# A change to a kernel

A Trainium2 kernel in Tile for eight cores. Each change is traced through the code before it is run; then its result is given, and at the end why.

## The inputs

From the reference program:

~~~python
kernel_name = 'mk_decoder_postln_d1_seqx_r2_c605c0'
~~~

The reference program's inputs, by name, type and shape, before any split over the cores:

~~~text
x: bfloat16 [8, 512, 512]
ctx_1024: bfloat16 [8, 120, 512]
L0_attn_Wq: bfloat16 [512, 512]
L0_attn_Wk: bfloat16 [512, 512]
L0_attn_Wv: bfloat16 [512, 512]
L0_attn_Wo: bfloat16 [512, 512]
L0_attn_bo: bfloat16 [512]
L0_xattn_Wq: bfloat16 [512, 512]
L0_xattn_bq: bfloat16 [512]
L0_xattn_Wk: bfloat16 [512, 512]
L0_xattn_bk: bfloat16 [512]
L0_xattn_Wv: bfloat16 [512, 512]
L0_xattn_bv: bfloat16 [512]
L0_xattn_Wo: bfloat16 [512, 512]
L0_xattn_bo: bfloat16 [512]
L0_ffn_Wq: bfloat16 [512, 512]
L0_ffn_keys: bfloat16 [4, 128, 2, 64]
L0_ffn_down_embed: bfloat16 [8192, 512]
L0_ffn_up_embed: bfloat16 [8192, 512]
L0_ffn_Wg: bfloat16 [2048, 512]
L0_ffn_Wu: bfloat16 [2048, 512]
L0_ffn_Wd: bfloat16 [512, 2048]
~~~

## The kernel

This version passes the check below.

~~~python
import numpy as np
import ml_dtypes
import concourse.bass as bass
import concourse.tile as tile
from concourse import mybir
BF = mybir.dt.bfloat16
F32 = mybir.dt.float32
U32 = mybir.dt.uint32
ACT = mybir.ActivationFunctionType
ALU = mybir.AluOpType
AX = mybir.AxisListType
N_CORES = 8
EPS = 1e-5
NG = 8
PLAN = [((0, 18), (18, 44), (66, 30), (62, 40)), ((8, 37), (45, 50), (105, 30), (106, 40)),
        ((35, 45), (85, 50), (145, 30), (150, 38)), ((75, 50), (130, 50), (180, 20), (190, 38))]
def input_shard_spec():
    cores = ("core_a", "core_b", "hbm")
    spec = {"x": (cores, None, None), "ctx_1024": (cores, None, None), "L0_ffn_Wd": (None, cores)}
    for n in ("L0_attn_Wq", "L0_attn_Wk", "L0_attn_Wv", "L0_attn_Wo", "L0_xattn_Wq", "L0_xattn_Wk", "L0_xattn_Wv",
              "L0_xattn_Wo", "L0_ffn_Wq", "L0_ffn_Wg", "L0_ffn_Wu"):
        spec[n] = (cores, None) if n in ("L0_ffn_Wg", "L0_ffn_Wu") else (("core_a", "core_b"), "hbm")
    return spec
def _consts():
    bf = ml_dtypes.bfloat16
    p = np.arange(128)
    ident = np.eye(128, dtype=np.float32)
    rotT = np.zeros((128, 128), np.float32)
    for j in range(64):
        rotT[2 * j + 1, 2 * j] = -1.0
        rotT[2 * j, 2 * j + 1] = 1.0
    sel = np.zeros((128, 4, 128), np.float32)
    for g in range(4):
        for c in range(4):
            sel[32 * g + c, c, :] = 1.0
    keep = np.where(p[None, :] >= p[:, None], 3.0e38, 0.0).astype(np.float32)
    inv = 1.0 / 10000.0 ** (np.arange(0, 32, 2, dtype=np.float32) / 32.0)
    ang = np.arange(512, dtype=np.float32)[None, :] * inv[(p % 32) // 2][:, None]
    cs = np.cos(ang).astype(np.float32)
    sn = np.sin(ang).astype(np.float32)
    mneg = np.where(p[:, None] >= p[None, :], 0.0, -320000.0).astype(np.float32)
    io8 = np.tile(np.arange(8, dtype=np.float32)[None, :], (128, 1))
    cb = np.concatenate([ident, rotT, sel.reshape(128, 512), keep, cs, mneg], axis=1).astype(bf)
    cf = np.concatenate([sn, io8], axis=1).astype(np.float32)
    return cb, cf
def kernel(tc: tile.TileContext, ins: dict, outs: list) -> None:
    nc = tc.nc
    V, S, G, T = nc.vector, nc.scalar, nc.gpsimd, nc.tensor
    out = outs[0]
    x_d = ins["x"][0]
    ctx_d = ins["ctx_1024"][0]
    cb_np, cf_np = _consts()
    cb_d = nc.inline_tensor(cb_np, "const_b")
    cf_d = nc.inline_tensor(cf_np, "const_f")
    from contextlib import ExitStack
    es = ExitStack()
    with es:
        const = es.enter_context(tc.sbuf_pool(name="const", bufs=1))
        wpool = es.enter_context(tc.sbuf_pool(name="w", bufs=1))
        work = es.enter_context(tc.sbuf_pool(name="work", bufs=2))
        ps_s = es.enter_context(tc.psum_pool(name="ps_s", bufs=4))
        ps_c = es.enter_context(tc.psum_pool(name="ps_c", bufs=2))
        ps_m = es.enter_context(tc.psum_pool(name="ps_m", bufs=1))
        ps_y = es.enter_context(tc.psum_pool(name="ps_y", bufs=1))
        dram = es.enter_context(tc.tile_pool(name="dram", bufs=1, space=bass.MemoryType.DRAM))
        table = dram.tile([8192, 1024], BF, name="table")
        stage_cm = tc.sbuf_pool(name="stage", bufs=1)
        stage = stage_cm.__enter__()
        GROUP = [list(range(8))]
        idt = const.tile([128, 128], BF, name="idt")
        nc.sync.dma_start(out=idt[:], in_=cb_d[:, 0:128])
        n1 = stage.tile([128, 4, 256], BF, name="n3", bufs=2)
        for a, wn in enumerate(("L0_attn_Wq", "L0_attn_Wk", "L0_attn_Wv", "L0_attn_Wo")):
            (nc.scalar if a % 2 == 0 else nc.sync).dma_start(out=n1[:, a, :], in_=ins[wn][:, :])
        x_b = const.tile([128, 4, 512], BF, name="x_b")
        nc.scalar.dma_start(out=x_b[:], in_=x_d.rearrange("(c p) d -> p c d", p=128))
        cb = const.tile([128, 1536], BF, name="cb")
        nc.sync.dma_start(out=cb[:, 128:1536], in_=cb_d[:, 128:1536])
        cf = const.tile([128, 520], F32, name="cf")
        nc.scalar.dma_start(out=cf[:], in_=cf_d[:, :])
        ident = idt[:]
        rotT = cb[:, 128:256]
        sel = cb[:, 256:768].rearrange("p (c n) -> p c n", c=4)
        keep = cb[:, 768:896]
        cosT = cb[:, 896:1408]
        sinT = cf[:, 0:512]
        mneg = cb[:, 1408:1536]
        id4 = const.tile([128, 128, 4], BF, name="id4")
        V.tensor_copy(id4[:], ident.unsqueeze(2).to_broadcast([128, 128, 4]))
        ident4 = id4[:]
        io8 = cf[:, 512:520]
        evac_n = [0]
        def evac(dst, src, scale=None):
            evac_n[0] += 1
            if scale is not None:
                S.activation(dst, src, ACT.Copy, scale=scale)
            elif evac_n[0] % 2:
                S.copy(dst, src)
            else:
                V.tensor_copy(dst, src)
        def gather_all(dst, src):
            with tc.collective(replica_groups=GROUP, shared_outs=[dst], sems=1) as cc:
                (recv,) = cc.sems
                cc.remote_dma_broadcast_einops(dst, src, remote_sem=recv, repeat="R p f -> S p R f")
                cc.wait_inc(recv, 16, acquire=[dst])
        def transpose_into(dst, srcs):
            n = srcs[0].shape[0]
            pt = ps_c.tile([128, 4, 128], BF, name="C")
            for k, src in enumerate(srcs):
                T.transpose(pt[:, k, 0:n], src, ident[0:n, 0:n])
            return pt[:, 0:len(srcs), 0:n]
        E1h = []
        for a in range(2):
            m1 = stage.tile([128, 4, 128], BF, name="m1", bufs=2)
            evac(m1[:], transpose_into(None, [n1[:, 2 * a + b, k * 128:(k + 1) * 128] for b in range(2) for k in range(2)]))
            E1 = (stage, wpool)[a].tile([128, 8, 512], BF, name="E1%d" % a)
            gather_all(E1[:], m1[:].rearrange("p j o -> p (j o)"))
            E1h.append(E1[:].rearrange("p (c h) (w k o) -> p w h k c o", h=2, w=2, k=2))
        def lhs_w(E, w, c, k):
            return E[:, w, k // 2, k % 2, c, :]
        def rhs_w(E, w, k):
            return E[:, w, k // 2, k % 2]
        xT = stage.tile([128, 4, 512], BF, name="xT")
        for c in range(4):
            evac(xT[:, c, :], transpose_into(None, [x_b[:, t, c * 128:(c + 1) * 128] for t in range(4)]).rearrange("p a b -> p (a b)"))
        n2 = stage.tile([128, 5, 256], BF, name="n2")
        for a, wn in enumerate(("L0_xattn_Wk", "L0_xattn_Wv", "L0_xattn_Wq", "L0_xattn_Wo", "L0_ffn_Wq")):
            nc.sync.dma_start(out=n2[:, a, :], in_=ins[wn][:, :])
        m2 = stage.tile([128, 10, 128], BF, name="m2")
        for js in ((0, 1, 2, 3), (4, 5, 6, 7), (8, 9)):
            evac(m2[:, js[0]:js[-1] + 1, :], transpose_into(None, [n2[:, j // 2, (j % 2) * 128:(j % 2 + 1) * 128] for j in js]))
        E2 = wpool.tile([128, 8, 1280], BF, name="E2")
        gather_all(E2[:], m2[:].rearrange("p j o -> p (j o)"))
        E2v = E2[:].rearrange("p (c h) (w k o) -> p w h k c o", h=2, w=5, k=2)
        pid = nc.sync.partition_id()
        tview = table[:, :].rearrange("(r p a j) d -> a p r (j d)", r=8, p=128, a=4)
        for a in range(4):
            tp, tn, tb = ((work, "P", 2), (work, "P", 2), (work, "P2", 1), (work, "act", 1))[a]
            tt = tp.tile([128, 2048], BF, name=tn, bufs=tb)
            tt = tt[:].rearrange("p (j d) -> p j d", j=2)
            for j, wn in enumerate(("L0_ffn_down_embed", "L0_ffn_up_embed")):
                src = ins[wn][bass.ds(pid * 1024, 1024), :].rearrange("(p a j) d -> a p j d", p=128, a=4)[a]
                nc.sync.dma_start(out=tt[:, :, j * 512:(j + 1) * 512], in_=src)
            gather_all(tview[a], tt.rearrange("p j d -> p (j d)"))
        brow = const.tile([128, 512], BF, name="brow")
        for g, wn in enumerate(("L0_attn_bo", "L0_xattn_bo", "L0_xattn_bv", "L0_xattn_bq")):
            nc.scalar.dma_start(out=brow[32 * g:32 * g + 1, :], in_=ins[wn][:].unsqueeze(0))
        def ones(g, n=128):
            return sel[32 * g:32 * g + 1, 0, 0:n]
        bk = const.tile([128, 4], BF, name="bk")
        with nc.allow_non_contiguous_dma("small bias"):
            nc.scalar.dma_start(out=bk[:], in_=ins["L0_xattn_bk"][:].rearrange("(c p) -> p c", p=128))
        SC2 = float(32 ** -0.5)
        kT = const.tile([128, 4, 512], BF, name="kT")
        qT_all = const.tile([128, 4, 512], BF, name="qT_all")
        v_a = const.tile([128, 4, 16, 33], BF, name="v_a")
        G.memset(v_a[:], 1.0)
        m_bufs = []
        for n in range(2):
            mb = const.tile([128, 128], BF, name="m_sb%d" % n)
            G.memset(mb[:], 0.0)
            m_bufs.append(mb)
        def rsqrt(dst, var):
            ve = work.tile([128, 1], F32, name="ve")
            V.tensor_scalar(ve[:], var, EPS, None, ALU.add)
            yi = work.tile([128, 1], U32, name="yi")
            V.tensor_scalar(yi[:], ve[:].bitcast(U32), -0.5, 1597463007.0, ALU.mult, ALU.add)
            cur = yi[:].bitcast(F32)
            a = work.tile([128, 1], F32, name="nra")
            b = work.tile([128, 1], F32, name="nrb")
            for n in range(2):
                V.scalar_tensor_tensor(a[:], cur, ve[:], cur, ALU.mult, ALU.mult)
                V.tensor_scalar(b[:], a[:], -0.5, 1.5, ALU.mult, ALU.add)
                if n < 1:
                    nx = work.tile([128, 1], F32, name="nrc")
                    V.tensor_tensor(nx[:], cur, b[:], ALU.mult)
                    cur = nx[:]
                else:
                    V.tensor_tensor(dst, cur, b[:], ALU.mult)
        def layernorm_stats(y):
            st = work.tile([128, 6], F32, name="st")
            V.bn_stats(st[:], y)
            ag = work.tile([128, 2], F32, name="ag")
            V.bn_aggr(ag[:], st[:])
            rs = work.tile([128, 1], F32, name="rs")
            rsqrt(rs[:], ag[:, 1:2])
            nm = work.tile([128, 1], F32, name="nm")
            V.scalar_tensor_tensor(nm[:], ag[:, 0:1], -1.0, rs[:], ALU.mult, ALU.mult)
            return ag, rs, nm
        def attention(i, qT, keys, vals, nkt, kp, masked_tile):
            self_attn = kp == 128
            ps, pn = (ps_m, "mm") if self_attn else (ps_c, "C")
            m_sb = m_bufs[0 if self_attn else 1]
            m_v = m_sb[:].rearrange("p (g c) -> p g c", g=4)
            if self_attn:
                nk = nkt * 128
                for c in range(4):
                    sp = [ps_s.tile([128, 512], F32, name="S") for g in range(4)]
                    for g in range(4):
                        T.matmul(sp[g][:, 0:nk], lhsT=qT[32 * g:32 * g + 32, c, :],
                                 rhs=keys[32 * g:32 * g + 32, c, 0:nk], start=True, stop=False)
                    for g in range(4):
                        T.matmul(sp[g][:, nk - 128:nk], lhsT=ident, rhs=mneg, start=False, stop=True)
                        V.tensor_reduce(m_v[:, g, c:c + 1], sp[g][:, 0:nk], AX.X, ALU.max, negate=True)
                    yield
                    yield
            else:
                for gp2 in range(2):
                    sp = [ps_c.tile([128, 512], F32, name="C") for j in range(2)]
                    sv = [s[:].rearrange("p (c k) -> p c k", c=4)[:, :, 0:kp] for s in sp]
                    for c in range(4):
                        for j in range(2):
                            g = gp2 * 2 + j
                            T.matmul(sv[j][:, c, :], lhsT=qT[32 * g:32 * g + 32, c, :],
                                     rhs=keys[32 * g:32 * g + 32, c, 0:kp], start=(c == 0 or not masked_tile), stop=not masked_tile)
                    if masked_tile:
                        for j in range(2):
                            T.matmul(sv[j], lhsT=ident, rhs=mneg[:, 0:kp].unsqueeze(1).to_broadcast([128, 4, kp]),
                                     start=False, stop=True)
                    for j in range(2):
                        V.tensor_reduce(m_v[:, 2 * gp2 + j, 0:4], sv[j], AX.X, ALU.max, negate=True)
                    yield
            mp = ps.tile([128, 4, 128], BF, name=pn)
            T.transpose(mp[:, 0, :], m_sb[:], ident)
            mT = work.tile([128, 128], BF, name="mT")
            V.tensor_copy(mT[:], mp[:, 0, :])
            o_sb = work.tile([128, 512], BF, name="o_sb")
            yield
            def normalize(ov, h0):
                rc = work.tile([128, 8], F32, name="rc")
                V.reciprocal(rc[:], ov[:, :, 32])
                V.tensor_tensor(o_sb[:, h0 * 32:h0 * 32 + 256].rearrange("p (h e) -> p h e", h=8), ov[:, :, 0:32],
                                rc[:].unsqueeze(2).to_broadcast([128, 8, 32]), ALU.mult)
            if self_attn:
                for c in range(4):
                    Pt = work.tile([128, 2048], BF, name="P", bufs=2)
                    P = Pt[:, 0:4 * nk].rearrange("p (g k q) -> p g k q", g=4, k=nkt)
                    sp = [ps_s.tile([128, 512], F32, name="S") for g in range(4)]
                    for kt in range(nkt):
                        for g in range(4):
                            r = slice(32 * g, 32 * g + 32)
                            T.matmul(sp[g][:, kt * 128:(kt + 1) * 128], lhsT=keys[r, c, kt * 128:(kt + 1) * 128],
                                     rhs=qT[r, c, :], start=(kt == 0), stop=False)
                    for kt in range(nkt):
                        for g in range(4):
                            r = slice(32 * g, 32 * g + 32)
                            T.matmul(sp[g][:, kt * 128:(kt + 1) * 128], lhsT=sel[r, c, :],
                                     rhs=mT[r, :], start=False, stop=(kt == nkt - 1))
                    for g in range(4):
                        S.activation(P[:, g].rearrange("p k q -> p (k q)"), sp[g][:, 0:nk], ACT.Exp, scale=1.0 / 32.0)
                    yield
                    yield
                    pm = P[:, :, nkt - 1, :]
                    V.tensor_tensor(pm, pm, keep.unsqueeze(1).to_broadcast([128, 4, 128]), ALU.min)
                    if c % 2 == 0:
                        o = ps_m.tile([128, 512], F32, name="mm")
                        ov = o[:, 0:264].rearrange("p (h e) -> p h e", h=8)
                    for g in range(4):
                        for kt in range(nkt):
                            T.matmul(ov[:, (c % 2) * 4 + g, :], lhsT=P[:, g, kt, :], rhs=vals[:, kt, 4 * c + g, :],
                                     start=(kt == 0), stop=(kt == nkt - 1))
                    if c % 2 == 1:
                        normalize(ov, 8 * (c // 2))
                        yield
            else:
                Pt = work.tile([128, 2048], BF, name="P2", bufs=1)
                P = Pt[0:kp].rearrange("p (h q) -> p h q", h=16)
                for gp2 in range(2):
                    sp = [ps_c.tile([128, 512], F32, name="C") for j in range(2)]
                    for c in range(4):
                        for j in range(2):
                            g = gp2 * 2 + j
                            r = slice(32 * g, 32 * g + 32)
                            T.matmul(sp[j][0:kp, c * 128:(c + 1) * 128], lhsT=keys[r, c, 0:kp], rhs=qT[r, c, :],
                                     start=(c == 0), stop=False)
                    for c in range(4):
                        for j in range(2):
                            g = gp2 * 2 + j
                            r = slice(32 * g, 32 * g + 32)
                            T.matmul(sp[j][0:kp, c * 128:(c + 1) * 128], lhsT=sel[r, c, 0:kp], rhs=mT[r, :],
                                     start=False, stop=(c == 3))
                    pd = P.rearrange("p (c g) q -> p g c q", g=4)
                    for j in range(2):
                        S.activation(pd[:, 2 * gp2 + j], sp[j][0:kp, :].rearrange("p (c q) -> p c q", c=4), ACT.Exp, scale=SC2)
                    yield
                if masked_tile:
                    V.tensor_tensor(P, P, keep[0:kp, :].unsqueeze(1).to_broadcast([kp, 16, 128]), ALU.min)
                for hf in range(2):
                    o = ps_c.tile([128, 512], F32, name="C")
                    ov = o[:, 0:264].rearrange("p (h e) -> p h e", h=8)
                    for hh in range(8):
                        T.matmul(ov[:, hh, :], lhsT=P[:, hf * 8 + hh, :], rhs=vals[0:kp, 0, hf * 8 + hh, :],
                                 start=True, stop=True)
                    normalize(ov, 8 * hf)
                yield
            return transpose4(o_sb[:], "oT", ps, pn)
        def transpose4(src, name, ps, pn):
            pt = ps.tile([128, 4, 128], BF, name=pn)
            for c in range(4):
                T.transpose(pt[:, c, :], src[:, c * 128:(c + 1) * 128], ident)
            dst = work.tile([128, 4, 128], BF, name=name, bufs={"hT": 3, "oT": 2}.get(name, 1))
            S.copy(dst[:], pt[:])
            return dst
        ctx_b = stage.tile([128, 512], BF, name="ctx_b")
        nc.sync.dma_start(out=ctx_b[0:120, :], in_=ctx_d)
        k2T = const.tile([128, 4, 120], BF, name="k2T")
        v2 = const.tile([128, 1, 16, 33], BF, name="v2")
        G.memset(v2[:], 1.0)
        kn = stage.tile([128, 2, 4, 64], BF, name="kn")
        for p in range(2):
            nc.sync.dma_start(out=kn[:, p], in_=ins["L0_ffn_keys"][:, :, p, :].rearrange("h k n -> k h n"))
        keysT = const.tile([128, 2, 2, 128], BF, name="keysT")
        def prep_cross():
            ctxT = stage.tile([128, 4, 120], BF, name="ctxT")
            V.tensor_copy(ctxT[:], transpose_into(None, [ctx_b[0:120, c * 128:(c + 1) * 128] for c in range(4)]))
            pk = ps_c.tile([128, 512], F32, name="C")
            pkv = pk[:].rearrange("p (c k) -> p c k", c=4)
            for c in range(4):
                for i in range(4):
                    T.matmul(pkv[:, c, 0:120], lhsT=lhs_w(E2v, 0, c, i), rhs=ctxT[:, i, :],
                             start=(i == 0), stop=(i == 3))
            V.tensor_tensor(k2T[:], pkv[:, :, 0:120], bk[:].unsqueeze(2).to_broadcast([128, 4, 120]), ALU.add)
            pv = ps_c.tile([128, 512], F32, name="C")
            for i in range(4):
                T.matmul(pv[0:120, :], lhsT=ctxT[:, i, :], rhs=rhs_w(E2v, 1, i), start=(i == 0), stop=False)
            T.matmul(pv[0:120, :], lhsT=ones(2, 120), rhs=brow[64:65, :], start=False, stop=True)
            S.copy(v2[0:120, 0, :, 0:32], pv[0:120, :].rearrange("p (h e) -> p h e", h=16))
        def prep_route():
            V.tensor_copy(keysT[:].rearrange("p a b k -> p (a b) k"), transpose_into(None, [
                kn[:, p, 2 * hh:2 * hh + 2, :].rearrange("k r n -> k (r n)") for p in range(2) for hh in range(2)]))
        def qkv():
            for c in range(4):
                for w, dst in ((0, qT_all), (1, kT)):
                    pq = ps_s.tile([128, 512], F32, name="S")
                    for k in range(4):
                        T.matmul(pq[:], lhsT=lhs_w(E1h[0], w, c, k), rhs=xT[:, k, :], start=(k == 0), stop=(k == 3))
                    qb = stage.tile([128, 512], BF, name="qb", bufs=2)
                    S.copy(qb[:], pq[:])
                    pr = ps_c.tile([128, 512], F32, name="C")
                    T.matmul(pr[:], lhsT=rotT, rhs=qb[:], start=True, stop=True)
                    t1 = stage.tile([128, 512], BF, name="t1", bufs=2)
                    t2 = stage.tile([128, 512], BF, name="t2", bufs=2)
                    V.tensor_tensor(t1[:], qb[:], cosT, ALU.mult)
                    V.tensor_tensor(t2[:], pr[:], sinT, ALU.mult)
                    V.tensor_tensor(dst[:, c, :], t1[:], t2[:], ALU.add)
            for i in range(4):
                pv = ps_s.tile([128, 512], F32, name="S")
                for k in range(4):
                    T.matmul(pv[:], lhsT=xT[:, k, i * 128:(i + 1) * 128], rhs=rhs_w(E1h[1], 0, k), start=(k == 0), stop=(k == 3))
                S.copy(v_a[:, i, :, 0:32], pv[:].rearrange("p (h e) -> p h e", h=16))
        def out_proj_ln(oT, WT, g, resid_b, resid, nm_):
            ps, pn = (ps_m, "mm") if nm_ == "x1" else (ps_c, "C")
            py = ps.tile([128, 512], F32, name=pn)
            T.matmul(py[:], lhsT=ones(g), rhs=brow[32 * g:32 * g + 1, :], start=True, stop=False)
            if resid_b is not None:
                T.matmul(py[:], lhsT=ident, rhs=resid_b, start=False, stop=False)
            for c in range(4):
                T.matmul(py[:], lhsT=oT[:, c, :], rhs=WT(c), start=False, stop=(c == 3))
            if resid is not None:
                y = work.tile([128, 512], F32, name="y", bufs=1)
                V.tensor_tensor(y[:], py[:], resid[:], ALU.add)
            else:
                y = py
            yield
            ag, rs, nm = layernorm_stats(y[:])
            xnb = work.tile([128, 512], BF, name=nm_ + "b", bufs=3 if nm_ == "x2" else 2)
            S.activation(xnb[:], y[:], ACT.Identity, bias=nm[:], scale=rs[:])
            xn = work.tile([128, 512], F32, name=nm_, bufs=1 if nm_ == "x2" else 2)
            if nm_ == "x2":
                V.tensor_scalar(xn[:], y[:], ag[:, 0:1], rs[:], ALU.subtract, ALU.mult)
            else:
                S.activation(xn[:], y[:], ACT.Identity, bias=nm[:], scale=rs[:])
            yield
            return xn, xnb
        def self_block(i):
            oT = yield from attention(i, qT_all[:, :, i * 128:(i + 1) * 128], kT, v_a, i + 1, 128, True)
            yield
            st[i]["x1"] = yield from out_proj_ln(oT, lambda c: rhs_w(E1h[1], 1, c), 0, x_b[:, i, :], None, "x1")
        def cross_block(i):
            x1, x1b = st[i]["x1"]
            x1T = transpose4(x1b[:], "x1T", ps_c, "C")
            yield
            pq = ps_c.tile([128, 512], F32, name="C")
            for c in range(4):
                for k in range(4):
                    T.matmul(pq[:, c * 128:(c + 1) * 128], lhsT=lhs_w(E2v, 2, c, k),
                             rhs=x1T[:, k, :], start=(c == 0 and k == 0), stop=False)
            for c in range(4):
                T.matmul(pq[:, c * 128:(c + 1) * 128], lhsT=brow[96:97, c * 128:(c + 1) * 128], rhs=ones(3), start=False, stop=(c == 3))
            q2 = work.tile([128, 4, 128], BF, name="q2", bufs=1)
            S.copy(q2[:], pq[:].rearrange("p (c t) -> p c t", c=4))
            yield
            oT = yield from attention(i, q2, k2T, v2, 1, 120, i == 0)
            yield
            st[i]["x2"] = yield from out_proj_ln(oT, lambda c: rhs_w(E2v, 3, c), 1, None, x1, "x2")
        def route(i):
            x2, x2b = st[i]["x2"]
            x2lo = work.tile([128, 512], BF, name="x2lo", bufs=3)
            V.tensor_tensor(x2lo[:], x2[:], x2b[:], ALU.subtract)
            hT = transpose4(x2b[:], "hT", ps_c, "C")
            lT = transpose4(x2lo[:], "lT", ps_c, "C")
            st[i]["hT"] = hT
            yield
            pq = ps_c.tile([128, 512], F32, name="C")
            for c in range(4):
                for k in range(4):
                    for n, src in ((0, hT), (1, lT)):
                        T.matmul(pq[:, c * 128:(c + 1) * 128], lhsT=lhs_w(E2v, 4, c, k),
                                 rhs=src[:, k, :], start=(k == 0 and n == 0), stop=(k == 3 and n == 1))
            qh = work.tile([128, 512], BF, name="qh", bufs=1)
            S.copy(qh[:], pq[:])
            ql = work.tile([128, 512], BF, name="ql", bufs=1)
            V.tensor_tensor(ql[:], pq[:], qh[:], ALU.subtract)
            yield
            sm = [ps_c.tile([128, 512], F32, name="C") for r in range(2)]
            for p in range(2):
                for hh in range(2):
                    c = 2 * p + hh
                    for n, q in ((0, qh), (1, ql)):
                        for r in range(2):
                            rr = slice(64 * r, 64 * r + 64)
                            T.matmul(sm[r][:, c * 128:(c + 1) * 128], lhsT=q[rr, c * 128:(c + 1) * 128],
                                     rhs=keysT[rr, p, hh, :], start=(n == 0), stop=(n == 1))
            sv = work.tile([128, 2, 4, 8], F32, name="sv")
            si = work.tile([128, 2, 4, 8], U32, name="si")
            for p in range(2):
                for h in range(4):
                    hh, r = h // 2, h % 2
                    src = sm[r][:, (2 * p + hh) * 128:(2 * p + hh + 1) * 128]
                    V.max(sv[:, p, h, :], src)
                    V.max_index(si[:, p, h, :], sv[:, p, h, :], src)
                yield
            yield
            alls = work.tile([128, 4, 8, 8], F32, name="alls", bufs=1)
            V.tensor_tensor(alls[:], sv[:, 0].unsqueeze(3).to_broadcast([128, 4, 8, 8]),
                            sv[:, 1].unsqueeze(2).to_broadcast([128, 4, 8, 8]), ALU.add)
            ts = work.tile([128, 4, 8], F32, name="ts")
            tp = work.tile([128, 4, 8], U32, name="tp")
            for h in range(4):
                a = alls[:, h].rearrange("p a b -> p (a b)")
                V.max(ts[:, h, :], a)
                V.max_index(tp[:, h, :], ts[:, h, :], a)
            yield
            eq = work.tile([128, 32, 8], F32, name="eq", bufs=1)
            cc = [None, None]
            for n in range(2):
                pi = work.tile([128, 32], U32, name="pi%d" % n)
                if n == 0:
                    V.tensor_scalar(pi[:], tp[:].rearrange("p a b -> p (a b)"), 3, None, ALU.logical_shift_right)
                else:
                    V.tensor_scalar(pi[:], tp[:].rearrange("p a b -> p (a b)"), 7, None, ALU.bitwise_and)
                V.tensor_tensor(eq[:], pi[:].unsqueeze(2).to_broadcast([128, 32, 8]),
                                io8.unsqueeze(1).to_broadcast([128, 32, 8]), ALU.is_equal)
                V.tensor_tensor(eq[:].rearrange("p (h k) i -> p h k i", h=4), eq[:].rearrange("p (h k) i -> p h k i", h=4),
                                si[:, n].unsqueeze(2).to_broadcast([128, 4, 8, 8]), ALU.mult)
                ci = work.tile([128, 32], F32, name="ci%d" % n)
                V.tensor_reduce(ci[:], eq[:], AX.X, ALU.add)
                cc[n] = ci
            ef = work.tile([128, 32], F32, name="ef")
            V.scalar_tensor_tensor(ef[:], cc[0][:], 128.0, cc[1][:], ALU.mult, ALU.add)
            ei = work.tile([128, 32], U32, name="ei")
            V.tensor_scalar(ei[:], ef[:], 8191.0, None, ALU.min)
            d = work.tile([128, 4, 8], F32, name="d")
            V.tensor_tensor(d[:], ts[:], ts[:, :, 0:1].to_broadcast([128, 4, 8]), ALU.subtract)
            S.activation(d[:], d[:], ACT.Exp)
            dn = work.tile([128, 4], F32, name="dn")
            V.tensor_reduce(dn[:], d[:], AX.X, ALU.add)
            V.reciprocal(dn[:], dn[:])
            pw = work.tile([128, 4, 8], F32, name="pw")
            V.scalar_tensor_tensor(pw[:], d[:], 0.5, dn[:].unsqueeze(2).to_broadcast([128, 4, 8]), ALU.mult, ALU.mult)
            st[i]["r"] = (x2b, ei, pw, x2lo)
            yield
        def experts(i):
            x2b, ei, pw, x2lo = st[i]["r"]
            y = ps_y.tile([128, 512], F32, name="Y")
            T.matmul(y[:], lhsT=ident, rhs=x2b[:], start=True, stop=False)
            T.matmul(y[:], lhsT=ident, rhs=x2lo[:], start=False, stop=False)
            w = work.tile([128, 32], F32, name="wdot")
            cf_ = work.tile([128, 32], BF, name="coef")
            pwf = pw[:].rearrange("p h k -> p (h k)")
            for h in range(8):
                if h == (6, 6, 6, 4)[i]:
                    act = st[i]["act"]
                    for f in range(16):
                        T.matmul(y[:], lhsT=act[:, f, :], rhs=E3[:, f // 2, 2048 + (f % 2) * 512:2048 + (f % 2) * 512 + 512],
                                 start=False, stop=False)
                rows = []
                for k in range(0, 4, 2):
                    s = h * 4 + k
                    gt = gp.tile([128, 2, 1024], BF, name="gt")
                    for n in range(2):
                        off = bass.IndirectOffsetOnAxis(ap=ei[:, s + n:s + n + 1], axis=0)
                        G.indirect_dma_start(out=gt[:, n, :], out_offset=None, in_=table[:, :], in_offset=off)
                        rows.append(gt[:, n, 512:1024])
                    junk = work.tile([128, 2, 512], BF, name="junk")
                    V.tensor_tensor(junk[:], gt[:, :, 0:512], x2b[:].unsqueeze(1).to_broadcast([128, 2, 512]), ALU.mult)
                    for n in range(2):
                        S.activation(junk[:, n], junk[:, n], ACT.Copy, accum_out=w[:, s + n:s + n + 1])
                hs = slice(h * 4, h * 4 + 4)
                t8 = work.tile([128, 4], F32, name="t8")
                S.activation(t8[:], w[:, hs], ACT.Tanh, scale=0.5)
                V.scalar_tensor_tensor(t8[:], t8[:], 1.0, w[:, hs], ALU.add, ALU.mult)
                V.tensor_tensor(cf_[:, hs], t8[:], pwf[:, hs], ALU.mult)
                dg = work.tile([128, 128, 4], BF, name="dg", bufs=2)
                V.tensor_tensor(dg[:], ident4, cf_[:, hs].unsqueeze(1).to_broadcast([128, 128, 4]), ALU.mult)
                for k in range(4):
                    T.matmul(y[:], lhsT=dg[:, :, k], rhs=rows[k], start=False, stop=(h == 7 and k == 3))
                yield
            st[i]["y"] = y
        def mlp(i):
            hT = st[i]["hT"]
            act = work.tile([128, 2048], BF, name="act", bufs=1)
            act = act[:].rearrange("p (f t) -> p f t", f=16)
            for fb in range(4):
                gu = [ps_s.tile([128, 512], F32, name="S") for j in range(2)]
                for j in range(2):
                    for f in range(4):
                        ff = fb * 4 + f
                        for k in range(4):
                            T.matmul(gu[j][:, f * 128:(f + 1) * 128], lhsT=E3[:, ff // 2, j * 1024 + k * 256 + (ff % 2) * 128:j * 1024 + k * 256 + (ff % 2) * 128 + 128],
                                     rhs=hT[:, k, :], start=(k == 0), stop=(k == 3))
                th = work.tile([128, 512], F32, name="th", bufs=1)
                S.activation(th[:], gu[0][:], ACT.Tanh, scale=0.5)
                V.scalar_tensor_tensor(th[:], th[:], 1.0, gu[0][:], ALU.add, ALU.mult)
                V.tensor_tensor(act[:, fb * 4:fb * 4 + 4, :].rearrange("p f t -> p (f t)"), th[:], gu[1][:], ALU.mult)
                yield
            st[i]["act"] = act
        def finish(i):
            y = st[i]["y"]
            ag, rs, nm = layernorm_stats(y[:])
            mine = work.tile([128, 512], BF, name="mine")
            S.activation(mine[:], y[:], ACT.Identity, bias=nm[:], scale=rs[:])
            every = gp.tile([128, 8, 512], BF, name="every", bufs=1)
            with tc.collective(replica_groups=[list(range(8))], shared_outs=[every[:]], sems=1) as cc:
                (recv,) = cc.sems
                cc.remote_dma_broadcast_einops(every[:], mine[:], remote_sem=recv, repeat="R p f -> S p R f")
                cc.wait_inc(recv, 16, acquire=[every[:]])
            for r in range(0, 8, 2):
                (nc.sync if r % 4 == 0 else nc.scalar if i == 3 else nc.sync).dma_start(
                    out=out[r:r + 2, i * 128:(i + 1) * 128, :].rearrange("r p d -> p r d"), in_=every[:, r:r + 2, :])
        st = [{} for _ in range(4)]
        def seq(*gens):
            for g in gens:
                yield from g
        def merge(streams):
            live = [[r, g, t, d / n] for r, g, t, d, n in streams]
            while live:
                cur = min((e for e in live if e[0]()), key=lambda e: e[2])
                try:
                    next(cur[1])
                    cur[2] += cur[3]
                except StopIteration:
                    live.remove(cur)
        def lazy(fn, i):
            yield from fn(i)
        qkv()
        m3 = stage.tile([128, 3072], BF, name="m3")
        for j, wn in enumerate(("L0_ffn_Wg", "L0_ffn_Wu")):
            n3 = stage.tile([128, 2, 512], BF, name="n3", bufs=2)
            nc.scalar.dma_start(out=n3[:], in_=ins[wn].rearrange("(h p) i -> p h i", p=128))
            for h in range(2):
                dst = m3[:, j * 1024:(j + 1) * 1024].rearrange("p (k h o) -> p h k o", k=4, h=2)[:, h]
                evac(dst, transpose_into(None, [n3[:, h, k * 128:(k + 1) * 128] for k in range(4)]))
        n4 = stage.tile([128, 4, 256], BF, name="n3", bufs=2)
        nc.scalar.dma_start(out=n4[:], in_=ins["L0_ffn_Wd"].rearrange("(c p) f -> p c f", p=128))
        for h in range(2):
            evac(m3[:, 2048 + h * 512:2048 + (h + 1) * 512].rearrange("p (c d) -> p c d", c=4),
                 transpose_into(None, [n4[:, c, h * 128:(h + 1) * 128] for c in range(4)]), 0.5)
        E3 = wpool.tile([128, 8, 3072], BF, name="E3")
        gather_all(E3[:], m3[:])
        prep_cross()
        prep_route()
        stage_cm.__exit__(None, None, None)
        gp = es.enter_context(tc.sbuf_pool(name="gath", bufs=NG, reuse_waits="tile"))
        def has(i, key):
            return lambda: key in st[i]
        def ex_fin(i):
            yield from experts(i)
            finish(i)
        streams = []
        for i in range(4):
            (a, b), (c, d), (e, f), (g, h) = PLAN[i]
            streams.append((lambda: True, self_block(i), a, b, 22))
            streams.append((has(i, "x1"), seq(lazy(cross_block, i), lazy(route, i)), c, d, 18))
            streams.append((has(i, "hT"), mlp(i), e, f, 4))
            streams.append((lambda i=i: "r" in st[i] and "act" in st[i] and (i == 0 or "y" in st[i - 1]), ex_fin(i), g, h, 8))
        merge(streams)
~~~

## The check

Each version is built for the chip and then run in the instruction-level simulator with its race detector on. The run must end, and the outputs must be finite and agree with the reference within bounds. A version can fail by a data race, a semaphore race, a deadlock, NaN or inf, wrong values, a read of memory that it has not written, or a refusal by the build. The simulator fills memory that was never written with NaN and refuses most reads of bytes that still belong to an earlier tile. Tile gives a tile its slot at its first write; tiles of one tag take their slots in the order in which the code first writes them, while other ready work may be reordered; a deadlock over slots is found when the kernel is built.

## Change 1, to the kernel above

~~~diff
--- before.py
+++ after.py
@@ -12,8 +12,8 @@
 N_CORES = 8
 EPS = 1e-5
 NG = 8
-PLAN = [((0, 18), (18, 44), (66, 30), (62, 40)), ((8, 37), (45, 50), (105, 30), (106, 40)),
-        ((35, 45), (85, 50), (145, 30), (150, 38)), ((75, 50), (130, 50), (180, 20), (190, 38))]
+PLAN = [((0, 18), (18, 30), (75, 30), (49, 25)), ((12, 30), (45, 40), (115, 30), (90, 30)),
+        ((35, 35), (75, 40), (145, 30), (125, 30)), ((60, 45), (108, 40), (165, 20), (160, 38))]
 def input_shard_spec():
     cores = ("core_a", "core_b", "hbm")
     spec = {"x": (cores, None, None), "ctx_1024": (cores, None, None), "L0_ffn_Wd": (None, cores)}
~~~

### Trace

1. The diff has one hunk: the constant `PLAN`. It alters start and length for all sixteen streams given to `merge`. No shape, operand, semaphore or pool changes. What moves is the order in which the generators emit code, and so the first-write order in the shared tags: `S`, `C`, `mm`, `Y`, `x1`, `q2`, `x2b`, `hT`, `ei`, `th`, `act`.

2. How `merge` picks. `live = [[r, g, t, d / n] ...]`; the ready entry with the smallest t runs one `next`, then gains d/n. The m-th `next` of a stream stands at start + (m-1)·d/n. Yield counts: `self_block` has 8+1+10 in attention, then 3, so 22. `cross_block` has 11 and `route` 7, so 18. `mlp` has 4 and `experts` 8. These agree with the constants 22, 18, 4 and 8.

3. Self and cross streams. `x1` is set at start+length: 18, 42, 70, 105. The cross streams start at 18, 45, 75, 108, so none is held back. Can `q2` (one buffer) or `C` (two) be caught between two cross blocks? Block 0 reads `q2` last in its 7th `next`, at 28, and block 1 starts at 45. Block 1 does so at 58.3 against a start of 75, and block 2 at 88.3 against 108. No overlap.

4. Route against the next cross block in `C`. Route 1 writes `sm` at 45+13·2.22=73.9 and finishes reading it at 76.1; cross 2 asks for `x1T`'s `C` tile at 75. The remaining reads, `V.max` and `V.max_index`, need no `C` tile, so the slots come free. Cross 3 at 108 is later than route 2's last `sm` read at 106.1. Closed.

5. `x1` has two buffers. `x1[2]` is written near 68, and cross 0 reads `x1[0]` at 33. `x1[3]` is written near 103, and cross 1 reads `x1[1]` by 65. Closed.

6. Expert streams need both `"r"` and `"act"`. `act` 0 is registered at 75+30=105. Expert 0 then has t=49 and ends at 74, so it emits everything at once. `mlp(1)` starts at 115, after those reads. `act` 1 is registered at 145; `mlp(2)` also stands at 145, but `mlp(1)` is earlier in the list and wins the tie. Expert 1 (90 to 120) then runs whole before `mlp(2)`. `ei[2]` at 112.8 follows expert 0, and `ei[3]` at 145.8 follows expert 1. These close.

7. The last pair: `mlp(2)` is (145, 30) and `mlp(3)` is (165, 20). `hT` 2 is set at 99.4 and `hT` 3 at 132.4, so both are ready. `mlp(2)` emits fb 0, 1, 2, 3 at 145, 152.5, 160, 167.5 and registers `act` at 175. `mlp(3)` emits fb 0 at 165. Thus block 0 of token tile 3 is written in the code between fb 2 and fb 3 of token tile 2. Formerly the start was 180, after expert 2 had passed h=6 (150+6·4.75=178.5).

8. Does that interleaving only stall? `act = work.tile([128, 2048], BF, name="act", bufs=1)` gives one slot. The first write of `act[3]` must wait for `act[2]` to be released, hence for its fb 3 write and for the h==6 matmuls of expert 2. Had those shared nothing with `mlp(3)`, reordering could emit them first.

9. They do share something: `th = work.tile([128, 512], F32, name="th", bufs=1)`. In code order the `th` of `mlp(3)` fb 0 (165) precedes the `th` of `mlp(2)` fb 3 (167.5). The former is last read by `V.tensor_tensor(act[:, fb * 4:fb * 4 + 4, :]..., th[:], gu[1][:], ALU.mult)`, the write into `act[3]`. The chain is: `act[3]` write waits for release of `act[2]`; that waits for `mlp(2)` fb 3's write into `act[2]`; that needs its own `th`; that waits for release of `mlp(3)` fb 0's `th`; that waits for the `act[3]` write. The cycle is closed.

10. Can another order dissolve it? Same-tag first writes keep code order, both tags have one buffer, and every other link is a data dependence. Expert 2 cannot release `act[2]` early either, since its matmuls read all sixteen f blocks, including fb 3's.

11. No new unordered access or illegal operand appears, because only emission order changed. The one fault is the slot cycle through `act` and `th`, certain on every schedule. The forecast is a deadlock found while building.

Verdict before the run: it deadlocks (chance of passing: 3 in 100).

### Result

The version deadlocked.

~~~text
concourse.bass_interp.DeadlockException: Deadlock detected!
Tile th_3865 (needed by I-3866, InstActivation from kernel.py::523) is waiting for a slot of tag 'th' (without tag= or offset=, a tile's tag is its name) of pool 'work' (bufs=1); all of that tag's slots are held by th_3827.
Tile Y_4291 (needed by I-4292, InstMatmult from kernel.py::476) is waiting for a slot of tag 'Y' (without tag= or offset=, a tile's tag is its name) of pool 'ps_y' (bufs=1); all of that tag's slots are held by Y_3907.
Tile act_3792 (needed by I-3830, InstTensorTensor from kernel.py::525) is waiting for a slot of tag 'act' (without tag= or offset=, a tile's tag is its name) of pool 'work' (bufs=1); all of that tag's slots are held by act_3652.
Tile S_3870 (needed by I-3887, InstMatmult from kernel.py::520) is waiting for a slot of tag 'S' (without tag= or offset=, a tile's tag is its name) of pool 'ps_s' (bufs=4); all of that tag's slots are held by S_3794, S_3831, S_3832, S_3869.
Tile gt_4360 (needed by I-4363, InstDMACopy from kernel.py::493) is waiting for a slot of tag 'gt' (without tag= or offset=, a tile's tag is its name) of pool 'gath' (bufs=8); all of that tag's slots are held by gt_4120, gt_4131, gt_4152, gt_4163, gt_4296, gt_4307, gt_4328, gt_4339.
Tile dg_4322 (needed by I-4323, InstTensorTensor from kernel.py::505) is waiting for a slot of tag 'dg' (without tag= or offset=, a tile's tag is its name) of pool 'work' (bufs=2); all of that tag's slots are held by dg_4146, dg_4178.
If the tiles on a line above must be live at the same time, raise bufs= for their tag or give some of them another tag.
Core 0, ins I-3867, InstTensorScalarPtr from kernel.py::524 deadlocked waiting for instruction I-3866, InstActivation from kernel.py::523 to complete in instruction I-3867
Core 0, ins I-3868, InstTensorTensor from kernel.py::525 deadlocked waiting for instruction I-3867, InstTensorScalarPtr from kernel.py::524 to complete in instruction I-3868
[cut]
~~~

## Trying a fix

Step 9 already names this cycle: `th_3865` waits on `th_3827`, while `act_3792` waits on `act_3652`. The fourth `PLAN` entry starts `mlp(3)` at 165. A repair must emit it after expert 2, as the former start of 180 did; all other new timings stay.

~~~diff
--- before.py
+++ after.py
@@ -14,5 +14,5 @@
 NG = 8
 PLAN = [((0, 18), (18, 30), (75, 30), (49, 25)), ((12, 30), (45, 40), (115, 30), (90, 30)),
-        ((35, 35), (75, 40), (145, 30), (125, 30)), ((60, 45), (108, 40), (165, 20), (160, 38))]
+        ((35, 35), (75, 40), (145, 30), (125, 30)), ((60, 45), (108, 40), (180, 20), (160, 38))]
 def input_shard_spec():
     cores = ("core_a", "core_b", "hbm")
~~~

`mlp(2)` registers `act` at 175; expert 2, standing at 125, is then emitted whole before `mlp(3)` starts at 180. Every wait of `act[3]` and `th` therefore points backwards. The self blocks also stay apart in `mm`: their `mp` requests at about 22.9, 47.7 and 76.4 follow the previous ends at 18, 42 and 70. No space or count changes. A hidden slot cycle remains a small risk. Chance of passing: 91 in 100.

The patched version passed the check.

The run confirms that moving `mlp(3)` behind `mlp(2)` cures the cycle for the check; the patched version was not run on a chip. "A repair must emit it after expert 2" is too strong: by the code, a start just after 167.5, or a shorter `mlp(2)`, would also do; neither was run. Nor did the former start of 180 emit it after the whole of expert 2: with expert 2 at (150, 38), h=6 stood at 178.5, but h=7 stood at 183.25, after block 0 of `mlp(3)`. Returning to 180 therefore gives up the earlier start of 165, with somewhat more order than needed; the other thirteen changed pairs stay.

## Why change 1 failed

The deciding rule is in the check's text: tiles of one tag are first written in code order. With `bufs=1` for both `act` and `th`, block 3 of `mlp(2)` therefore has to come in the code before block 0 of `mlp(3)`. Before the change the start of 180 kept that order. `act[3]` then waits only for expert 2, which needs nothing from `mlp(3)`.

On a chip. The build stops while the instructions are being ordered, so no program exists and nothing reaches a chip.

The trace in hindsight. Steps 7 to 10 decided it, and their order of blocks holds.

Step 1 is false in "alters start and length for all sixteen streams": `(0, 18)` and `(145, 30)` are unchanged, so fourteen pairs change, seven in both numbers, four in start only and three in length only. This matters little to the verdict, though the unchanged `(145, 30)` is half of the fault. Step 1's list of tags is also too wide: `mm`, `Y`, `x1`, `q2`, `x2b`, `hT`, `ei` and `act` still go in the order of the token tiles.

The result bears out step 10's answer that no other order dissolves the cycle. The patched version passed with every other new timing kept, which fits steps 3 to 6, where those timings were found to close.

To carry over. When a change to stream timings lets two instances of a generator interleave, list the tags that both take and their slot counts (here one each for `act` and `th`, four for `S`), both those held across its yields (`act`) and those taken anew in each block (`th` and `S`), and check whether a block of the later instance can take the last free slot of a tag that the earlier needs again, while waiting for a slot that the earlier still holds.
